# A change to a kernel

A Trainium2 kernel in Tile for eight cores. Each change is traced through the code before it is run; then its result is given, and at the end why.

## The inputs

From the reference program:

~~~python
kernel_name = 'mk_pixart_resid_d2_seqx_r8_27b010'
~~~

The reference program's inputs, by name, type and shape, before any split over the cores:

~~~text
x: bfloat16 [16, 128, 128]
ctx_1024: bfloat16 [16, 128, 128]
condB_tau: bfloat16 [16]
fside_BxS2_0: bfloat16 [16, 128]
L0_xcond_Wq: bfloat16 [128, 128]
L0_xcond_bq: bfloat16 [128]
L0_xcond_Wk: bfloat16 [128, 128]
L0_xcond_bk: bfloat16 [128]
L0_xcond_Wv: bfloat16 [128, 128]
L0_xcond_bv: bfloat16 [128]
L0_xcond_Wo: bfloat16 [128, 128]
L0_xcond_bo: bfloat16 [128]
L0_ffn_Wg: bfloat16 [128, 8]
L0_ffn_W1: bfloat16 [8, 128, 512]
L0_ffn_b1: bfloat16 [8, 512]
L0_ffn_W2: bfloat16 [8, 512, 128]
L0_ffn_b2: bfloat16 [8, 128]
L1_xcond_Wq: bfloat16 [128, 128]
L1_xcond_bq: bfloat16 [128]
L1_xcond_Wk: bfloat16 [128, 128]
L1_xcond_bk: bfloat16 [128]
L1_xcond_Wv: bfloat16 [128, 128]
L1_xcond_bv: bfloat16 [128]
L1_xcond_Wo: bfloat16 [128, 128]
L1_xcond_bo: bfloat16 [128]
L1_ffn_Wg: bfloat16 [128, 8]
L1_ffn_bg: bfloat16 [8]
L1_ffn_W1: bfloat16 [8, 128, 512]
L1_ffn_b1: bfloat16 [8, 512]
L1_ffn_W2: bfloat16 [8, 512, 128]
L1_ffn_b2: bfloat16 [8, 128]
~~~

## The kernel

This version passes the check below.

~~~python
import numpy as np
import ml_dtypes
import concourse.bass as bass
import concourse.tile as tile
from concourse import mybir
from concourse.replica_groups import get_cc_xor_peer_info
BF = mybir.dt.bfloat16
F32 = mybir.dt.float32
I32 = mybir.dt.int32
ACT = mybir.ActivationFunctionType
ALU = mybir.AluOpType
AX = mybir.AxisListType
B8 = ("core_a", "core_b", "hbm")
E = 8
POOL_RS = ("m10", "m11")
SQ8 = 1.0 / float(np.sqrt(8.0))
def input_shard_spec():
    return {
        "x": (B8, None, None),
        "ctx_1024": (B8, None, None),
        "condB_tau": (B8,),
        "fside_BxS2_0": (B8, None),
    }
SEQUENCE = [
    6, 7, 93, 94, 27, 28, 29, 30, 11, 56, 57, 58, 59, 12, 31, 32, 33, 0, 8, 13, 19, 14, 1, 20,
    15, 16, 3, 10, 34, 35, 36, 21, 22, 25, 60, 23, 26, 37, 9, 40, 61, 2, 24, 39, 38, 41, 42, 62,
    4, 5, 63, 64, 65, 66, 68, 43, 44, 45, 46, 47, 67, 17, 69, 70, 50, 51, 48, 72, 18, 53, 52, 73,
    54, 85, 74, 71, 75, 55, 96, 76, 97, 86, 79, 87, 80, 81, 98, 99, 82, 95, 83, 100, 101, 102, 84, 103,
    119, 148, 111, 149, 104, 92, 105, 106, 115, 77, 150, 151, 152, 88, 123, 49, 78, 89, 153, 116, 112, 144, 107, 154,
    155, 108, 109, 156, 113, 110, 124, 120, 132, 117, 158, 157, 159, 114, 133, 118, 163, 127, 121, 122, 90, 136, 128, 145,
    175, 129, 125, 91, 224, 225, 137, 160, 161, 162, 140, 141, 226, 130, 176, 126, 131, 134, 200, 164, 201, 192, 193, 138,
    135, 179, 139, 142, 206, 207, 143, 167, 146, 204, 205, 202, 147, 203, 171, 227, 180, 228, 168, 210, 181, 208, 209, 196,
    211, 165, 229, 166, 184, 230, 231, 169, 170, 188, 232, 233, 172, 173, 174, 234, 235, 236, 217, 177, 178, 185, 186, 189,
    182, 216, 183, 197, 237, 239, 190, 187, 191, 194, 195, 238, 198, 240, 243, 244, 199, 241, 256, 245, 242, 214, 246, 215,
    257, 258, 212, 259, 213, 247, 250, 219, 248, 260, 251, 252, 222, 249, 261, 263, 262, 264, 265, 253, 254, 255, 291, 292,
    267, 293, 294, 270, 266, 268, 272, 295, 296, 218, 297, 269, 273, 271, 298, 299, 274, 275, 276, 279, 220, 277, 278, 310,
    301, 318, 306, 280, 300, 302, 281, 282, 283, 285, 303, 286, 287, 314, 284, 304, 307, 343, 311, 308, 305, 315, 327, 312,
    335, 344, 288, 223, 345, 346, 319, 221, 322, 323, 336, 309, 316, 339, 289, 313, 347, 328, 340, 324, 317, 348, 349, 320,
    321, 325, 350, 351, 352, 358, 359, 353, 331, 354, 326, 355, 329, 330, 332, 370, 356, 357, 374, 362, 360, 361, 379, 363,
    366, 367, 375, 376, 333, 334, 364, 365, 337, 338, 371, 368, 341, 290, 395, 369, 342, 372, 373, 380, 383, 384, 377, 378,
    387, 388, 396, 381, 382, 391, 392, 385, 389, 386, 390, 397, 393, 394,
]
SECOND = {
    12, 14, 16, 33, 36, 85, 87, 92, 102, 116, 129, 154, 181, 205, 213, 265,
}
class Bank:
    def __init__(self, kind, shape, dt, name):
        self.kind, self.shape, self.dt, self.name = kind, shape, dt, name
        self.left, self.slot, self.end, self._t = 0, None, 0.0, None
    def __getitem__(self, i):
        return self._t[i]
class Op:
    def __init__(self, eng, dur, fn, deps, banks, bonus):
        self.eng, self.dur, self.fn, self.deps, self.banks, self.bonus = eng, dur, fn, deps, banks, bonus
        self.users, self.level, self.start, self.end, self.alts, self.rows, self.same = [], 0.0, None, None, [], 128, None
class Order:
    OUT = {"pe": 190.0, "act": 150.0, "dve": 140.0, "pool": 160.0, "dma": 0.0}
    SAME = {"pe": 0.0, "act": 130.0, "dve": 120.0, "pool": 60.0}
    def __init__(self, kinds, name="b"):
        self.name = name
        self.ops, self.last, self.readers, self.kinds = [], {}, {}, kinds
        self.n, self.given = 0, set()
        self.bonus = None
    def bank(self, kind, shape, dt=F32):
        self.n += 1
        return Bank(kind, shape, dt, f"{self.name}{kind}{self.n}")
    def ready(self, key, t):
        o = Op("dma", 0.0, None, [], [], 0.0)
        o.start = o.end = t
        self.last.setdefault(key, []).append(o)
    def op(self, eng, dur, fn, r=(), w=(), banks=(), alts=()):
        deps = []
        for k in list(r) + list(w):
            deps += self.last.get(k, [])
        for k in w:
            deps += self.readers.get(k, [])
        o = Op(eng, dur, fn, list(dict.fromkeys(deps)), list(banks), self.bonus)
        o.alts = list(alts)
        for d in o.deps:
            d.users.append(o)
        for k in r:
            assert k in self.last or k in self.given, k
            self.readers.setdefault(k, []).append(o)
        for k in w:
            self.last.setdefault(k, []).append(o)
            self.readers[k] = []
        for b in banks:
            b.left += 1
        self.ops.append(o)
        return o
    def order(self):
        seen, stack = set(), [(o, False) for o in self.ops]
        while stack:
            o, back = stack.pop()
            if back:
                o.lead = o.bonus if o.bonus is not None else max([u.lead for u in o.users], default=0.0)
                o.level = o.dur + max([u.level + (self.SAME[o.eng] if u.eng == o.eng else self.OUT[o.eng]) for u in o.users], default=0.0)
            elif id(o) not in seen:
                seen.add(id(o))
                stack.append((o, True))
                stack += [(u, False) for u in o.users if id(u) not in seen]
        for o in self.ops:
            o.level += o.lead
        free = {"pe": 0.0, "act": 1500.0, "dve": 800.0, "pool": 5500.0}
        slots = {k: [0.0] * n for k, n in self.kinds.items()}
        todo, done, rows = list(self.ops), [], 128
        while todo:
            cand = []
            for o in todo:
                if any(d.end is None for d in o.deps):
                    continue
                bank_t = 0.0
                for k in slots:
                    need = sum(b.slot is None and b.kind == k for b in o.banks)
                    if need:
                        bank_t = max(bank_t, (sorted(s for s in slots[k] if s is not None) + [1e18] * need)[need - 1])
                if bank_t >= 1e18:
                    continue
                pickd = None
                for eng, dur, fn in [(o.eng, o.dur, o.fn)] + o.alts:
                    t = max(free[eng], bank_t)
                    if eng == "pe" and o.rows != rows:
                        dur += 109.0
                    if eng == "pe" and t < 5000.0:
                        dur *= 1.7
                    for d in o.deps:
                        t = max(t, d.end + (self.SAME[eng] if d.eng == eng else self.OUT[d.eng]))
                    if pickd is None or t + dur < pickd[0] + pickd[2]:
                        pickd = (t, eng, dur, fn)
                cand.append((pickd, o))
            assert cand, "no instruction can be ordered"
            first = min(cand, key=lambda c: c[0][0])
            near = [c for c in cand if c[0][1] == first[0][1] and c[0][0] <= first[0][0] + 20.0]
            (t, eng, dur, fn), o = max(near, key=lambda c: c[1].level)
            for b in o.banks:
                if b.slot is None:
                    b.slot = min((s, i) for i, s in enumerate(slots[b.kind]) if s is not None)[1]
                    slots[b.kind][b.slot] = None
            rows = o.rows if eng == "pe" else rows
            o.eng, o.dur, o.fn, o.start, o.end = eng, dur, fn, t, t + dur
            free[eng] = o.end
            for b in o.banks:
                b.left -= 1
                b.end = max(b.end, o.end + self.OUT[eng])
                if b.left == 0:
                    slots[b.kind][b.slot] = b.end
            todo.remove(o)
            done.append(o)
        return done
    def placed(self, seq, second):
        free = {"pe": 0.0, "act": 1500.0, "dve": 800.0, "pool": 5500.0}
        slots, rows, done = {k: [0.0] * n for k, n in self.kinds.items()}, 128, []
        assert sorted(seq) == list(range(len(self.ops)))
        for i in seq:
            o = self.ops[i]
            if i in second:
                o.eng, o.dur, o.fn = o.alts[0]
            t = free[o.eng]
            for b in o.banks:
                if b.slot is None:
                    when, b.slot = min((s, i) for i, s in enumerate(slots[b.kind]) if s is not None)
                    slots[b.kind][b.slot] = None
                    t = max(t, when)
            if o.eng == "pe":
                o.dur += 109.0 * (o.rows != rows)
                rows = o.rows
            for d in o.deps:
                t = max(t, d.end + ((o.same or self.SAME[o.eng]) if d.eng == o.eng else self.OUT[d.eng]))
            if o.eng == "pe" and t < 5000.0:
                o.dur *= 1.7
            o.start, o.end = t, t + o.dur
            free[o.eng] = o.end
            for b in o.banks:
                b.left -= 1
                b.end = max(b.end, o.end + self.OUT[o.eng])
                if b.left == 0:
                    slots[b.kind][b.slot] = b.end
            done.append(o)
        return done
    def as_recorded(self):
        free = {k: list(range(n)) for k, n in self.kinds.items()}
        for o in self.ops:
            for b in o.banks:
                if b.slot is None:
                    b.slot = free[b.kind].pop(0)
                b.left -= 1
                if b.left == 0:
                    free[b.kind].append(b.slot)
        return self.ops
    def keep_busy(self, done, fn, start, share):
        res, end = [], start
        for o in done:
            if o.eng == "pe":
                stop = end + (o.start - 40.0 - end) * share
                while True:
                    dur = 107.0 if end < 5000.0 else 56.0
                    if end + dur > stop:
                        break
                    f = Op("pe", dur, fn, [], [], 0.0)
                    f.start, f.end = end, end + dur
                    res.append(f)
                    end += dur
                end = max(end, o.end)
            res.append(o)
        return res
def mmc(n):
    return max(25.0, 0.495 * n + 2.5)
def dps(n, ptr=0):
    return (62 + n) * 1.04 + 60 * ptr
def dsb(n, ptr=0):
    return (66 + n) * 1.04 + 60 * ptr
def aps(n, ptr=0):
    return (61 + n) * 0.833 + 93 * ptr
def asb(n, ptr=0):
    return (112 + n) * 0.833 + 93 * ptr
def kernel(tc, ins, outs):
    nc = tc.nc
    out = outs[0]
    pe, dve, act, pool, sp = nc.tensor, nc.vector, nc.scalar, nc.gpsimd, nc.sync
    tab = np.zeros((128, 132), np.float32)
    tab[:, 0:128] = np.eye(128)
    for p in range(128):
        tab[p, 128 + (p % 32) // 8] = 1.0
    tab_d = nc.inline_tensor(tab.astype(ml_dtypes.bfloat16), name="tab")
    KINDS = {"h": 4, "m": 3}
    BASE = {"h": 0, "m": 4, "fill": 7}
    S = Order(KINDS)
    with (
        tc.sbuf_pool(name="w", bufs=1) as wp,
        tc.psum_pool(name="ps", bufs=1) as ps,
        tc.tile_pool(name="dr", bufs=1, space=bass.MemoryType.DRAM) as dp,
        nc.allow_non_contiguous_dma(reason="small bias and per-key tables"),
    ):
        cnt = [0]
        kept, replay, scratch, mark = {}, {}, [], [False]
        def T(shape, dt=BF):
            key = (tuple(shape), dt)
            if key in replay and replay[key]:
                return replay[key].pop(0)
            cnt[0] += 1
            t = wp.tile(shape, dt, name=f"t{cnt[0]}")
            kept.setdefault(key, []).append(t)
            if mark[0]:
                scratch.append(t)
            return t
        KB = 1024
        hw_t, sw_t, q_t, hw_done = [190.0], [1500.0], [0.0], []
        def load(eng, key, out_, in_, nbytes):
            eng.dma_start(out=out_, in_=in_)
            x = max(7.0, nbytes / (330.0 if nbytes > 100 * KB else 180.0))
            if eng is pool:
                issue = sw_t[0]
                sw_t[0] += 520.0
            else:
                issue = hw_t[0]
                if len(hw_done) >= 8:
                    issue = max(issue, hw_done[-8])
                hw_t[0] = issue + 364.0
            st = max(issue + 1000.0, q_t[0])
            q_t[0] = st + x
            if eng is not pool:
                hw_done.append(st + x + 900.0)
            S.ready(key, st + x + 900.0)
        zero = T([128, 128])
        dve.memset(zero[:], 0.0)
        act.preload_act_table_set("natural_log_exp_and_others")
        x0, ctx, tabt = T([128, 2, 128]), T([128, 2, 128]), T([128, 132])
        ident = tabt[:, 0:128]
        WN = ("k", "q", "v", "o")
        wraw = [T([128, 4, 128]) for l in range(2)]
        tau, dlt, rows, dltb = T([128, 2]), T([128, 2]), T([128, 6, 128]), T([128, 2, 128])
        dve.memset(rows[:], 0.0)
        w1, wb, w2, wgr, wgb, b2 = {}, {}, {}, {}, {}, {}
        for l in range(2):
            w1[l], wb[l], w2[l] = T([128, E, 512]), T([128, E, 512]), T([128, E, 4, 128])
            wgr[l], wgb[l], b2[l] = T([128, E]), T([128, E]), T([128, 128])
            dve.memset(wgb[l][96:128], 0.0)
            dve.memset(wgr[l][96:128], 0.0)
            dve.memset(b2[l][:], 0.0)
        load(sp, "x0", x0[:], ins["x"].rearrange("b s d -> s b d"), 64 * KB)
        load(act, "ctx", ctx[:], ins["ctx_1024"].rearrange("b s d -> s b d"), 64 * KB)
        load(sp, "tab", tabt[:], tab_d[:], 33 * KB)
        load(act, "wr0k", wraw[0][:, 0, :], ins["L0_xcond_Wk"][:], 32 * KB)
        load(sp, "tau", tau[:], ins["condB_tau"][:].unsqueeze(0).to_broadcast([128, 2]), 4 * KB)
        load(act, "wr0q", wraw[0][:, 1, :], ins["L0_xcond_Wq"][:], 32 * KB)
        load(sp, "wr0v", wraw[0][:, 2, :], ins["L0_xcond_Wv"][:], 32 * KB)
        load(sp, "dlt", dlt[:], ins["fside_BxS2_0"].rearrange("b s -> s b"), 30 * KB)
        for i, n in enumerate(("bq", "bv", "bo")):
            load(pool, f"{n}0", rows[0:1, i, :], ins[f"L0_xcond_{n}"][:].unsqueeze(0), 256)
        load(sp, "wr0o", wraw[0][:, 3, :], ins["L0_xcond_Wo"][:], 32 * KB)
        for l in range(2):
            load(sp, f"b1{l}", w1[l][127:128], ins[f"L{l}_ffn_b1"][:].unsqueeze(0), 8 * KB)
            load(sp, f"wgr{l}", wgr[l][0:127, :], ins[f"L{l}_ffn_Wg"][0:127, :], 2 * KB)
            load(sp, f"wgb{l}", wgb[l][0:127, :], ins[f"L{l}_ffn_Wg"][127:128, :].to_broadcast([127, E]), 2 * KB)
            if l == 1:
                load(sp, "wgr1", wgr[1][127:128, :], ins["L1_ffn_bg"][:].unsqueeze(0), 16)
            if l == 1:
                load(sp, "dltb", dltb[:], ins["fside_BxS2_0"].rearrange("b s -> (b s)").unsqueeze(0).to_broadcast([128, 256]).rearrange("p (b s) -> p b s", b=2), 64 * KB)
            load(pool if l == 0 else sp, f"b2{l}", b2[l][0:E], ins[f"L{l}_ffn_b2"][:], 2 * KB)
            for up in (True, False):
                for h in range(2):
                    es = slice(4 * h, 4 * h + 4)
                    if up:
                        load(sp, f"w1{l}{h}", w1[l][0:127, es, :], ins[f"L{l}_ffn_W1"][es, 0:127].rearrange("e d f -> d e f"), 508 * KB)
                        load(sp, f"wb{l}{h}", wb[l][0:127, es, :], ins[f"L{l}_ffn_W1"][es, 127:128, :].rearrange("e d f -> d e f").to_broadcast([127, 4, 512]), 508 * KB)
                    else:
                        load(sp, f"w2{l}{h}", w2[l][:, es], ins[f"L{l}_ffn_W2"][es].rearrange("e (p c) d -> p e c d", c=4), 512 * KB)
            if l == 0:
                for i, n in enumerate(WN):
                    load(sp, f"wr1{n}", wraw[1][:, i, :], ins[f"L1_xcond_W{n}"][:], 32 * KB)
                for i, n in enumerate(("bq", "bv", "bo")):
                    load(sp, f"{n}1", rows[0:1, 3 + i, :], ins[f"L1_xcond_{n}"][:].unsqueeze(0), 256)
        ones = T([128, 128])
        epst = T([128, 1], F32)
        dve.memset(ones[:], 0.0)
        dve.memset(ones[0:1], 1.0)
        dve.memset(epst[:], 1e-5)
        half = T([128, 1], F32)
        dve.memset(half[:], -0.5)
        xnm, gbs = {}, {}
        for l in range(2):
            for t in range(2):
                xnm[l, t] = T([128, 128])
                dve.memset(xnm[l, t][:, 127:128], 1.0)
                gbs[l, t] = T([128, 128])
                pool.memset(gbs[l, t][:, E:128], 0.0)
        dltb_s, exact_bufs = None, None
        def evac(dst, src, n, half, **k):
            S.op("dve", dps(n // 2 if half else n), lambda: dve.tensor_copy(dst, src()), alts=[("act", aps(n), lambda: act.copy(dst, src()))], **k)
        exps = []
        def layernorm(tag, xk, xt, xn, w):
            st, mv, lv, rs, xnT = T([128, 6], F32), T([128, 2], F32), T([128, 1], F32), T([128, 1], F32), T([128, 128])
            S.op("dve", 202, lambda: dve.bn_stats(st[:], xt), r=xk, w=[tag + "st"])
            S.op("dve", 75, lambda: dve.bn_aggr(mv[:], st[:]), r=[tag + "st"], w=[tag + "mv"])
            if tag in POOL_RS:
                S.op("dve", 70, lambda: dve.tensor_scalar(lv[:], mv[:, 1:2], 1e-5, None, ALU.add), r=[tag + "mv"], w=[tag + "lv"])
                S.op("pool", 505, lambda: pool.tensor_tensor(rs[:], lv[:], half[:], ALU.pow), r=[tag + "lv"], w=[tag + "rs"])
            else:
                exps.append(S.op("act", 188, lambda: act.activation(lv[:], mv[:, 1:2], ACT.Ln, bias=epst[:]), r=[tag + "mv"], w=[tag + "lv"]))
                exps.append(S.op("act", 94, lambda: act.activation(rs[:], lv[:], ACT.Exp, scale=-0.5), r=[tag + "lv"], w=[tag + "rs"]))
            S.op("dve", 256, lambda: dve.tensor_scalar(xn[:, 0:w], xt[:, 0:w], mv[:, 0:1], rs[:], ALU.subtract, ALU.mult), r=xk + [tag + "rs"], w=[tag + "xn"])
            p = S.bank("m", [128, 128], BF)
            S.op("pe", mmc(128), lambda: pe.transpose(p[:], xn[:], ident), r=[tag + "xn", "tab"], w=[tag + "p"], banks=[p])
            evac(xnT[:], lambda: p[:], 128, 1, r=[tag + "p"], w=[tag + "xnT"], banks=[p])
            return tag + "xnT", xnT
        tau_s, mtau, ed = T([128, 2], F32), T([128, 2, 4], F32), T([128, 2], F32)
        S.op("dve", 70, lambda: dve.tensor_scalar(tau_s[:], tau[:], SQ8, None, ALU.mult), r=["tau"], w=["tau_s"])
        for b in range(2):
            S.op("dve", 131, lambda b=b: dve.tensor_scalar(mtau[:, b, :], tabt[:, 128:132], tau_s[:, b : b + 1], None, ALU.mult), r=["tau_s", "tab"], w=[f"mtau{b}"])
        exps.append(S.op("act", 95, lambda: act.activation(ed[:], dlt[:], ACT.Exp, scale=SQ8), r=["dlt"], w=["ed"]))
        NOK = 66
        off, okt, edlim = T([128, NOK], F32), T([128, NOK]), T([128, 2], F32)
        S.op("pool", 177, lambda: pool.tensor_scalar(edlim[:], ed[:], 1e-13, 1e13, ALU.max, ALU.min), r=["ed"], w=["edlim"])
        S.op("pool", 146, lambda: pool.tensor_tensor(off[:, 64:66], edlim[:], ed[:], ALU.subtract), r=["edlim", "ed"], w=["off"])
        ctxT = T([128, 256])
        p_ctx = S.bank("m", [128, 256], BF)
        for b in range(2):
            S.op("pe", mmc(128), lambda b=b: pe.transpose(p_ctx[:, 128 * b : 128 * b + 128], ctx[:, b, :], ident), r=["ctx", "tab"], w=["ctxp"], banks=[p_ctx])
        evac(ctxT[:], lambda: p_ctx[:], 256, 1, r=["ctxp"], w=["ctxT"], banks=[p_ctx])
        wT = [T([128, 4, 128]) for l in range(2)]
        kz = T([128, 2, 2, 4, 128])
        vA = T([128, 2, 2, 16, 9])
        for l in range(2):
            S.op("dve", 100, lambda l=l: dve.tensor_copy(vA[:, l, :, :, 8], ed[:].unsqueeze(2).to_broadcast([128, 2, 16])), r=["ed"], w=[f"va{l}o"])
        def attn_weights(l):
            S.bonus = None
            for i, n in enumerate(WN):
                p = S.bank("m", [128, 128], BF)
                S.op("pe", mmc(128), lambda p=p, i=i: pe.transpose(p[:], wraw[l][:, i, :], ident), r=[f"wr{l}{n}", "tab"], w=[f"wtp{l}{n}"], banks=[p])
                evac(wT[l][:, i, :], lambda p=p: p[:], 128, 1, r=[f"wtp{l}{n}"], w=[f"wt{l}{n}"], banks=[p])
        def keys_values(l, exact=False):
            for b in range(2):
                p = S.bank("m", [128, 128])
                if not exact:
                    S.op("pe", mmc(128), lambda p=p, b=b: pe.matmul(p[:], wT[l][:, 0, :], ctxT[:, 128 * b : 128 * b + 128], start=True, stop=True), r=[f"wt{l}k", "ctxT"], w=[f"kp{l}{b}"], banks=[p])
                    def by_act(p=p, b=b):
                        for j in range(4):
                            act.activation(kz[:, l, b, j, :], p[:], ACT.Copy, scale=mtau[:, b, j : j + 1])
                    S.op("dve", 602, lambda p=p, b=b: dve.tensor_tensor(kz[:, l, b], p[:].unsqueeze(1).to_broadcast([128, 4, 128]), mtau[:, b, :].unsqueeze(2).to_broadcast([128, 4, 128]), ALU.mult), r=[f"kp{l}{b}", f"mtau{b}"], w=[f"kz{l}{b}"], banks=[p], alts=[("act", 4 * aps(128, 1), by_act)])
                pv = S.bank("m", [128, 128])
                def vmm(pv=pv, b=b):
                    pe.matmul(pv[:], ones[:], rows[:, 3 * l + 1, :], start=True, stop=False)
                    pe.matmul(pv[:], ctxT[:, 128 * b : 128 * b + 128], wT[l][:, 2, :], start=False, stop=True)
                S.op("pe", 2 * mmc(128), vmm, r=[f"wt{l}v", "ctxT", f"bv{l}"], w=[f"vp{l}{b}"], banks=[pv])
                if exact:
                    S.op("act", 251, lambda pv=pv, b=b: act.copy(vA[:, l, b, :, 0:8], pv[:].rearrange("k (h e) -> k h e", e=8)), r=[f"vp{l}{b}"], w=[f"va{l}{b}"], banks=[pv])
                    continue
                S.op("act", 251, lambda pv=pv, b=b: act.activation(vA[:, l, b, :, 0:8], pv[:].rearrange("k (h e) -> k h e", e=8), ACT.Copy, scale=ed[:, b : b + 1]), r=[f"vp{l}{b}", "ed"], w=[f"va{l}{b}"], banks=[pv])
        LEAD = 2500.0
        def attention(l, b, xk, xin, xout, xok, exact=False):
            tag, mark[0] = f"a{l}{b}", True
            S.bonus = LEAD * (1 - b)
            xn = T([128, 128])
            nk, xnT = layernorm(tag, xk, xin, xn, 128)
            q = S.bank("m", [128, 128])
            S.op("pe", mmc(128), lambda: pe.matmul(q[:], rows[:, 3 * l, :], ones[:], start=True, stop=False), r=[f"bq{l}"], w=[tag + "q0"], banks=[q])
            S.op("pe", mmc(128), lambda: pe.matmul(q[:], wT[l][:, 1, :], xnT[:], start=False, stop=True), r=[f"wt{l}q", nk, tag + "q0"], w=[tag + "q"], banks=[q])
            qT, pT = T([128, 128]), T([128, 4, 4, 128])
            evac(qT[:], lambda: q[:], 128, 0, r=[tag + "q"], w=[tag + "qT"], banks=[q])
            scs = [S.bank("h", [128, 4, 128]) for g in range(4)]
            o = S.bank("m", [128, 16, 9])
            def score(gs):
                for j in range(4):
                    for g in gs:
                        r = slice(32 * g, 32 * g + 32)
                        kk = kz[r, l, b, j, :]
                        pe.matmul(scs[g][:, j, :], qT[r, :] if exact else kk, kk if exact else qT[r, :], start=True, stop=True, skip_group_check=True)
            for gs in ((0, 1), (2, 3)):
                S.op("pe", 4 * mmc(128), lambda gs=gs: score(gs), r=[tag + "qT", f"kz{l}{b}"], w=[f"{tag}s{g}" for g in gs], banks=[scs[g] for g in gs]).rows = 32
            for g in range(4):
                if exact:
                    raw, cen, mx, ex = exact_bufs[g % 2]
                    S.op("dve", 600, lambda g=g, raw=raw: dve.tensor_tensor(raw[:], scs[g][:], dltb_s[:, b : b + 1, :].to_broadcast([128, 4, 128]), ALU.add), r=[f"{tag}s{g}", "dltb_s"], w=[f"{tag}raw{g}"], banks=[scs[g]])
                    S.op("dve", 600, lambda raw=raw, mx=mx: dve.reduce_max(mx[:], raw[:], axis=AX.X), r=[f"{tag}raw{g}"], w=[f"{tag}mx{g}"])
                    S.op("dve", 600, lambda raw=raw, cen=cen, mx=mx: dve.tensor_tensor(cen[:], raw[:], mx[:].unsqueeze(2).to_broadcast([128, 4, 128]), ALU.subtract), r=[f"{tag}raw{g}", f"{tag}mx{g}"], w=[f"{tag}cen{g}"])
                    exps.append(S.op("act", 478, lambda cen=cen, ex=ex: act.activation(ex[:], cen[:], ACT.Exp), r=[f"{tag}cen{g}"], w=[f"{tag}ex{g}"]))
                    tp = S.bank("m", [128, 4, 128], BF)
                    def flip(tp=tp, ex=ex):
                        for j in range(4):
                            pe.transpose(tp[:, j, :], ex[:, j, :], ident)
                    S.op("pe", 4 * 66, flip, r=[f"{tag}ex{g}"], w=[f"{tag}tp{g}"], banks=[tp])
                    S.op("act", 478, lambda g=g, tp=tp: act.copy(pT[:, g], tp[:]), r=[f"{tag}tp{g}"], w=[f"{tag}p{g}"], banks=[tp])
                else:
                    exps.append(S.op("act", 478, lambda g=g: act.activation(pT[:, g], scs[g][:], ACT.Exp), r=[f"{tag}s{g}"], w=[f"{tag}p{g}"], banks=[scs[g]]))
            for g in range(4):
                def pv(g=g):
                    for j in range(4):
                        h = 4 * g + j
                        pe.matmul(o[:, h, :], pT[:, g, j, :], vA[:, l, b, h, :], start=True, stop=True, skip_group_check=True)
                S.op("pe", 4 * 26, pv, r=[f"{tag}p{g}", f"va{l}{b}", f"va{l}o"], w=[tag + "o"], banks=[o])
            rd, ao, aoT = T([128, 16, 1], F32), T([128, 16, 8]), T([128, 128])
            S.op("dve", 165, lambda: dve.reciprocal(rd[:], o[:, :, 8:9]), r=[tag + "o"], w=[tag + "rd"], banks=[o])
            if not exact:
                lim, at = T([128, 16], F32), 16 * (2 * l + b)
                S.op("pool", 212, lambda: pool.tensor_scalar(lim[:], rd[:, :, 0], 1e-30, 1e15, ALU.max, ALU.min), r=[tag + "rd"], w=[tag + "lim"])
                S.op("pool", 176, lambda: pool.tensor_tensor(off[:, at : at + 16], lim[:], rd[:, :, 0], ALU.subtract), r=[tag + "lim", tag + "rd"], w=["off"])
            S.op("dve", 202, lambda: dve.tensor_tensor(ao[:], o[:, :, 0:8], rd[:].to_broadcast([128, 16, 8]), ALU.mult), r=[tag + "o", tag + "rd"], w=[tag + "ao"], banks=[o])
            p = S.bank("m", [128, 128], BF)
            S.op("pe", mmc(128), lambda: pe.transpose(p[:], ao[:].rearrange("q h e -> q (h e)"), ident), r=[tag + "ao"], w=[tag + "aop"], banks=[p])
            evac(aoT[:], lambda: p[:], 128, 1, r=[tag + "aop"], w=[tag + "aoT"], banks=[p])
            r = S.bank("m", [128, 128])
            S.op("pe", mmc(128), lambda: pe.matmul(r[:], ones[:], rows[:, 3 * l + 2, :], start=True, stop=False), r=[f"bo{l}", tag + "ao"], w=[tag + "r0"], banks=[r])
            S.op("pe", mmc(128), lambda: pe.matmul(r[:], aoT[:], wT[l][:, 3, :], start=False, stop=True), r=[tag + "aoT", f"wt{l}o", tag + "r0"], w=[tag + "r"], banks=[r])
            S.op("dve", 202, lambda: dve.tensor_tensor(xout, r[:], xin, ALU.add), r=[tag + "r"] + xk, w=[xok], banks=[r])
            mark[0] = False
        wg = {}
        def expert_weights(l):
            S.bonus = None
            for e in range(E):
                def sub(eng, e=e):
                    eng.tensor_tensor(w1[l][0:127, e], w1[l][0:127, e], wb[l][0:127, e], ALU.subtract)
                S.op("pool", 1105, lambda f=sub: f(pool), r=[f"w1{l}{e // 4}", f"wb{l}{e // 4}"], w=[f"we{l}{e}"], alts=[("dve", dsb(256), lambda f=sub: f(dve))] if l == 0 else [])
            wgf = T([128, E], F32)
            wg[l] = T([128, 2, E])
            S.op("pool", 155, lambda: pool.tensor_tensor(wgf[:], wgr[l][:], wgb[l][:], ALU.subtract), r=[f"wgr{l}", f"wgb{l}"], w=[f"wgf{l}"])
            S.op("pool", 130, lambda: pool.tensor_copy(wg[l][:, 0, :], wgf[:]), r=[f"wgf{l}"], w=[f"wgh{l}"])
            S.op("pool", 155, lambda: pool.tensor_tensor(wg[l][:, 1, :], wgf[:], wg[l][:, 0, :], ALU.subtract), r=[f"wgf{l}", f"wgh{l}"], w=[f"wg{l}"])
        def moe(l, t, xk, xin, xout, xok):
            tag, mark[0] = f"m{l}{t}", True
            S.bonus = LEAD * (1 - t)
            nk, xnT = layernorm(tag, xk, xin, xnm[l, t], 127)
            lg = S.bank("m", [128, E])
            def router():
                pe.matmul(lg[:], xnT[:], wg[l][:, 0, :], start=True, stop=False)
                pe.matmul(lg[:], xnT[:], wg[l][:, 1, :], start=False, stop=True)
            S.op("pe", 50, router, r=[nk, f"wg{l}"], w=[tag + "lg"], banks=[lg])
            top, sm, z, u, g0, gat = T([128, 8], F32), T([128, 1], F32), T([128, E], F32), T([128, E], F32), T([128, E], F32), T([128, E], F32)
            gb, gT = gbs[l, t], T([128, 128])
            S.op("dve", 73, lambda: dve.max(top[:], lg[:]), r=[tag + "lg"], w=[tag + "top"], banks=[lg])
            S.op("dve", 69, lambda: dve.tensor_tensor(sm[:], top[:, 0:1], top[:, 1:2], ALU.add), r=[tag + "top"], w=[tag + "sm"])
            S.op("dve", 133, lambda: dve.tensor_scalar(z[:], lg[:], top[:, 1:2], None, ALU.max), r=[tag + "top", tag + "lg"], w=[tag + "z"], banks=[lg])
            if l == 0:
                exps.append(S.op("act", 193, lambda: act.activation(u[:], z[:], ACT.Exp, scale=-2.0, bias=sm[:]), r=[tag + "z", tag + "sm"], w=[tag + "u"]))
                u1 = T([128, E], F32)
                S.op("dve", 73, lambda: dve.tensor_scalar(u1[:], u[:], 1.0, 1e30, ALU.add, ALU.min), r=[tag + "u"], w=[tag + "u1"])
                S.op("dve", 119, lambda: dve.reciprocal(g0[:], u1[:]), r=[tag + "u1"], w=[tag + "g0"])
            else:
                sm2 = T([128, 1], F32)
                S.op("dve", 69, lambda: dve.tensor_scalar(sm2[:], sm[:], -0.5, None, ALU.mult), r=[tag + "sm"], w=[tag + "sm2"])
                S.op("act", 193, lambda: act.activation(u[:], z[:], ACT.Tanh, bias=sm2[:]), r=[tag + "z", tag + "sm2", "gelu"], w=[tag + "u"])
                S.op("dve", 73, lambda: dve.tensor_scalar(g0[:], u[:], 0.5, 0.5, ALU.mult, ALU.add), r=[tag + "u"], w=[tag + "g0"])
            S.op("dve", 138, lambda: dve.scalar_tensor_tensor(gat[:], lg[:], top[:, 1:2], g0[:], ALU.is_ge, ALU.mult), r=[tag + "lg", tag + "top", tag + "g0"], w=[tag + "gat"], banks=[lg])
            w1v = w1[l][:].rearrange("d e (p c) -> d e c p", c=4)
            prev = [xk, xin]
            for e in range(E):
                h = S.bank("h", [128, 4, 128])
                hT = T([128, 4, 128])
                he, ye = f"{tag}h{e}", f"{tag}y{e}"
                def up(h=h, e=e):
                    for c in range(4):
                        pe.matmul(h[:, c, :], w1v[:, e, c, :], xnT[:], start=True, stop=True, skip_group_check=True)
                S.op("pe", 4 * mmc(128), up, r=[nk, f"we{l}{e}", f"b1{l}"], w=[he], banks=[h])
                if l == 1:
                    S.op("act", 478, lambda h=h, hT=hT: act.activation(hT[:], h[:], ACT.Gelu), r=[he, "gelu"], w=[he + "T"], banks=[h])
                else:
                    S.op("act", 478, lambda h=h, hT=hT: act.activation(hT[:], h[:], ACT.Relu), r=[he], w=[he + "T"], banks=[h], alts=[("dve", 598, lambda h=h, hT=hT: dve.tensor_scalar(hT[:], h[:], 0.0, None, ALU.max))])
                y = S.bank("m", [128, 128])
                def down(y=y, hT=hT, e=e):
                    for c in range(4):
                        pe.matmul(y[:], hT[:, c, :], w2[l][:, e, c, :], start=(c == 0), stop=(c == 3), skip_group_check=True)
                S.op("pe", 4 * mmc(128), down, r=[he + "T", f"w2{l}{e // 4}"], w=[ye], banks=[y])
                last = e == E - 1
                acc = None if last else T([128, 128], F32)
                dst = xout if last else acc[:]
                S.op("dve", 263, lambda dst=dst, y=y, e=e, pv=prev[1]: dve.scalar_tensor_tensor(dst, y[:], gat[:, e : e + 1], pv, ALU.mult, ALU.add), r=prev[0] + [ye, tag + "gat"], w=[xok if last else ye + "a"], banks=[y]).same = 200.0
                prev = [[ye + "a"], dst]
                if e == 3:
                    S.op("dve", 73, lambda: dve.tensor_copy(gb[:, 0:E], gat[:]), r=[tag + "gat"], w=[tag + "gb"])
                    gp = S.bank("m", [128, 128], BF)
                    S.op("pe", mmc(128), lambda: pe.transpose(gp[:], gb[:], ident), r=[tag + "gb"], w=[tag + "gp"], banks=[gp])
                    evac(gT[:], lambda: gp[:], 128, 1, r=[tag + "gp"], w=[tag + "gT"], banks=[gp])
                    bp = S.bank("m", [128, 128])
                    S.op("pe", mmc(128), lambda: pe.matmul(bp[:], gT[:], b2[l][:], start=True, stop=True), r=[tag + "gT", f"b2{l}"], w=[tag + "bp"], banks=[bp])
                    nx = T([128, 128], F32)
                    S.op("dve", 202, lambda nx=nx, pv=prev[1]: dve.tensor_tensor(nx[:], bp[:], pv, ALU.add), r=prev[0] + [tag + "bp"], w=[tag + "nx"], banks=[bp])
                    prev = [[tag + "nx"], nx[:]]
            mark[0] = False
        x1, x2, x3 = [[T([128, 128], F32) for t in range(2)] for i in (1, 2, 3)]
        x4 = [T([128, 128]) for t in range(2)]
        onesc, cnts, bad = T([128, 128]), T([128, 1], F32), T([128, 1], I32)
        bads, worst = T([128, 8, 1], I32), T([128, 1], I32)
        again = T([128, 8, 128])
        dve.memset(onesc[:], 1.0)
        flag = []
        def network(exact):
            del exps[:]
            if not exact:
                attn_weights(0)
            keys_values(0, exact)
            for t in range(2):
                attention(0, t, ["x0"], x0[:, t, :], x1[t][:], f"x1{t}", exact)
            if not exact:
                expert_weights(0)
            for t in range(2):
                moe(0, t, [f"x1{t}"], x1[t][:], x2[t][:], f"x2{t}")
            if not exact:
                attn_weights(1)
            keys_values(1, exact)
            if not exact:
                expert_weights(1)
            for t in range(2):
                attention(1, t, [f"x2{t}"], x2[t][:], x3[t][:], f"x3{t}", exact)
            S.ready("gelu", 0.0)
            S.bonus = None
            pre = S.op("act", 1283, lambda: act.preload_act_table_set("gelu_and_others"), w=["gelu"])
            if not exact:
                S.bonus = 1e5
                p = S.bank("m", [128, NOK])
                S.op("dve", 130, lambda: dve.tensor_scalar(okt[:], off[:], 0.0, None, ALU.is_equal), r=["off"], w=["okt"])
                S.op("pe", 50, lambda: pe.matmul(p[:], onesc[:], okt[:], start=True, stop=True), r=["okt"], w=["okp"], banks=[p])
                S.op("dve", 130, lambda: dve.reduce_sum(cnts[:], p[:], axis=AX.X), r=["okp"], w=["cnts"], banks=[p])
                S.op("dve", 70, lambda: dve.tensor_scalar(bad[:], cnts[:], -1.0, float(128 * NOK), ALU.mult, ALU.add), r=["cnts"], w=["bad"])
                S.op("pool", 1000, lambda: cc.remote_dma_broadcast_einops(bads[:], bad[:], remote_sem=cc.sems[2], repeat="R p f -> S p R f"), r=["bad"], w=["sent"])
                S.bonus = None
            for t in range(2):
                moe(1, t, [f"x3{t}"], x3[t][:], x4[t][:], f"x4{t}")
            if not exact:
                S.bonus = 1e6
                S.op("pool", 2500, lambda: cc.wait_inc(cc.sems[2], 16, acquire=[bads[:]]), r=["sent", "m11rs"], w=["bads"])
                S.op("dve", 430, lambda: dve.reduce_max(worst[:], bads[:, :, 0], axis=AX.X), r=["bads"], w=["worst"])
                S.op("pe", 300, lambda: flag.append(nc.values_load(worst[0:1], min_val=0, max_val=128 * NOK)), r=["worst"], w=["flag"])
                S.bonus = None
            for o_ in exps:
                pre.deps.append(o_)
                o_.users.append(pre)
        def emit(order):
            for o_ in order:
                for b in o_.banks:
                    if b._t is None:
                        b._t = ps.tile(b.shape, b.dt, name=b.name, offset=2048 * (BASE[b.kind] + b.slot))
                o_.fn()
        network(False)
        every = [dp.tile([8, 128, 128], BF, name=f"every{t}", addr_space="Local") for t in range(2)]
        ahead = dp.tile([8, 128, 1], I32, name="ahead", addr_space="Local")
        for t in range(2):
            sp.dma_start(out=every[t][:].rearrange("b s d -> (b s d)").rearrange("(p c) -> p c", p=128), in_=w2[1][:, 0:2].rearrange("p e c d -> p (e c d)"))
        fill_t = ps.tile([128, 512], F32, name="fill", offset=2048 * BASE["fill"])
        def fill():
            pe.matmul(fill_t[:, 0:128], zero[:], zero[:], start=True, stop=True)
        def fallback():
            nonlocal S, dltb_s, exact_bufs
            with tc.If(flag[0] > 0):
                S = Order(KINDS, "f")
                S.given = {"x0", "tab", "ctxT", "dltb", *(f"{k}{l}" for l in range(2) for k in ("bq", "bv", "bo", "wg", "b1", "b2")), *(f"wt{l}{n}" for l in range(2) for n in WN), *(f"we{l}{e}" for l in range(2) for e in range(E)), *(f"w2{l}{h}" for l in range(2) for h in range(2)), *(f"kz{l}{b}" for l in range(2) for b in range(2))}
                for key, ts in kept.items():
                    replay[key] = [t_ for t_ in ts if t_ in scratch]
                dltb_s = T([128, 2, 128], F32)
                exact_bufs = [(T([128, 4, 128], F32), T([128, 4, 128], F32), T([128, 4], F32), T([128, 4, 128])) for i in range(2)]
                S.op("dve", 300, lambda: dve.tensor_scalar(dltb_s[:], dltb[:], SQ8, None, ALU.mult), r=["dltb"], w=["dltb_s"])
                for l in range(2):
                    S.op("dve", 100, lambda l=l: dve.memset(vA[:, l, :, :, 8], 1.0), w=[f"va{l}o"])
                act.preload_act_table_set("natural_log_exp_and_others")
                network(True)
                emit(S.as_recorded())
                cc.remote_dma_broadcast_einops(again[:], x4[0][:], remote_sem=cc.sems[3], repeat="R p f -> S p R f")
                cc.wait_inc(cc.sems[3], 16, acquire=[again[:]])
                sp.dma_start(out=out.rearrange("(r t) s d -> t s r d", t=2)[0], in_=again[:])
        def exchange(cc, t, sem, first):
            for arm in tc.SwitchCoreId([mybir.EngineType.Pool]):
                rank = arm.logical % 8
                route = [get_cc_xor_peer_info(arm.logical - rank + r, r, node_id_4=arm.node_id_4) for r in range(8)]
                if rank:
                    to = route[rank]
                    if not first:
                        cc.remote_dma(ahead[rank], bad[:], remote_sem=sem, pid=to.peer_pid, routing_id=to.peer_routing_id, dma_engine_mask=to.peer_dma_mask)
                    cc.remote_dma(every[t][rank], x4[t][:], remote_sem=sem, pid=to.peer_pid, routing_id=to.peer_routing_id, dma_engine_mask=to.peer_dma_mask)
                else:
                    if first:
                        cc.wait_entry_barrier(synchronizes=[every[0][:], every[1][:]])
                    arrivals = sum(bin(route[r].peer_dma_mask).count("1") for r in range(1, 8))
                    cc.wait_inc(sem, arrivals if first else 2 * arrivals, acquire=[every[t][:]] if first else [every[t][:], ahead[:]])
            rows_of = out.rearrange("(r t) s d -> t r s d", t=2)[t]
            act.dma_start(out=rows_of[0], in_=x4[t][:])
            sp.dma_start(out=rows_of[1:8], in_=every[t][1:8])
        order = S.keep_busy(S.placed(SEQUENCE, SECOND), fill, 500.0, 1.0)
        first_send = next(i for i, o_ in enumerate(order) if o_ in S.last["sent"])
        with tc.manual_schedule():
            emit(order[:first_send])
        with tc.collective(replica_groups=[list(range(8))], shared_outs=[every[0][:], every[1][:], ahead[:], bads[:], again[:]], sems=4) as cc:
            with tc.manual_schedule():
                emit(order[first_send:])
            exchange(cc, 0, cc.sems[0], True)
            fallback()
            exchange(cc, 1, cc.sems[1], False)
~~~

## The check

Each version is built for the chip and then run in the instruction-level simulator with its race detector on. The run must end, and the outputs must be finite and agree with the reference within bounds. A version can fail by a data race, a semaphore race, a deadlock, NaN or inf, wrong values, a read of memory that it has not written, or a refusal by the build. The simulator fills memory that was never written with NaN and refuses most reads of bytes that still belong to an earlier tile. Tile gives a tile its slot at its first write; tiles of one tag take their slots in the order in which the code first writes them, while other ready work may be reordered; a deadlock over slots is found when the kernel is built. The race detector takes semaphore waits and drains, with what follows from them, as order. Queue order serves between TensorE's matmuls and transposes, except in the row-tile case below; on another engine it does not order a compute instruction's write after an earlier compute instruction's read, whatever the distance. It also counts as data races, when nothing orders them, two engines on one PSUM bank and 32-partition quadrant, reads included; two matmuls from different row tiles of one tiling mode into one bank and quadrant; and two Pool instructions in which different Q7 cores both read or both write the same 16 partitions, the cores being counted from each operand's start partition. A wait on an engine's compute instruction covers its earlier compute instructions. Most reads of SBUF or PSUM bytes last written under another tensor's name are refused, padding included.

## Change 1, to the kernel above

~~~diff
--- before.py
+++ after.py
@@ -22,26 +22,26 @@
         "fside_BxS2_0": (B8, None),
     }
 SEQUENCE = [
-    6, 7, 93, 94, 27, 28, 29, 30, 11, 56, 57, 58, 59, 12, 31, 32, 33, 0, 8, 13, 19, 14, 1, 20,
-    15, 16, 3, 10, 34, 35, 36, 21, 22, 25, 60, 23, 26, 37, 9, 40, 61, 2, 24, 39, 38, 41, 42, 62,
-    4, 5, 63, 64, 65, 66, 68, 43, 44, 45, 46, 47, 67, 17, 69, 70, 50, 51, 48, 72, 18, 53, 52, 73,
-    54, 85, 74, 71, 75, 55, 96, 76, 97, 86, 79, 87, 80, 81, 98, 99, 82, 95, 83, 100, 101, 102, 84, 103,
-    119, 148, 111, 149, 104, 92, 105, 106, 115, 77, 150, 151, 152, 88, 123, 49, 78, 89, 153, 116, 112, 144, 107, 154,
-    155, 108, 109, 156, 113, 110, 124, 120, 132, 117, 158, 157, 159, 114, 133, 118, 163, 127, 121, 122, 90, 136, 128, 145,
-    175, 129, 125, 91, 224, 225, 137, 160, 161, 162, 140, 141, 226, 130, 176, 126, 131, 134, 200, 164, 201, 192, 193, 138,
-    135, 179, 139, 142, 206, 207, 143, 167, 146, 204, 205, 202, 147, 203, 171, 227, 180, 228, 168, 210, 181, 208, 209, 196,
-    211, 165, 229, 166, 184, 230, 231, 169, 170, 188, 232, 233, 172, 173, 174, 234, 235, 236, 217, 177, 178, 185, 186, 189,
-    182, 216, 183, 197, 237, 239, 190, 187, 191, 194, 195, 238, 198, 240, 243, 244, 199, 241, 256, 245, 242, 214, 246, 215,
-    257, 258, 212, 259, 213, 247, 250, 219, 248, 260, 251, 252, 222, 249, 261, 263, 262, 264, 265, 253, 254, 255, 291, 292,
-    267, 293, 294, 270, 266, 268, 272, 295, 296, 218, 297, 269, 273, 271, 298, 299, 274, 275, 276, 279, 220, 277, 278, 310,
-    301, 318, 306, 280, 300, 302, 281, 282, 283, 285, 303, 286, 287, 314, 284, 304, 307, 343, 311, 308, 305, 315, 327, 312,
-    335, 344, 288, 223, 345, 346, 319, 221, 322, 323, 336, 309, 316, 339, 289, 313, 347, 328, 340, 324, 317, 348, 349, 320,
-    321, 325, 350, 351, 352, 358, 359, 353, 331, 354, 326, 355, 329, 330, 332, 370, 356, 357, 374, 362, 360, 361, 379, 363,
-    366, 367, 375, 376, 333, 334, 364, 365, 337, 338, 371, 368, 341, 290, 395, 369, 342, 372, 373, 380, 383, 384, 377, 378,
-    387, 388, 396, 381, 382, 391, 392, 385, 389, 386, 390, 397, 393, 394,
+    27, 28, 6, 7, 56, 57, 29, 30, 58, 8, 11, 59, 31, 0, 1, 2, 12, 13, 32, 14, 33, 19, 60, 20,
+    15, 34, 3, 9, 10, 16, 35, 36, 25, 26, 61, 62, 21, 22, 93, 94, 95, 37, 39, 63, 64, 23, 40, 17,
+    38, 41, 43, 44, 42, 65, 24, 66, 68, 45, 46, 47, 18, 50, 69, 67, 72, 4, 51, 52, 53, 70, 54, 55,
+    71, 96, 73, 5, 74, 75, 76, 97, 98, 79, 48, 99, 88, 82, 80, 81, 83, 87, 77, 100, 86, 85, 101, 102,
+    84, 148, 111, 112, 103, 104, 149, 106, 105, 150, 151, 115, 123, 90, 136, 152, 107, 108, 109, 110, 119, 153, 124, 113,
+    154, 89, 132, 116, 127, 114, 155, 156, 157, 158, 120, 117, 133, 49, 118, 163, 78, 128, 159, 137, 121, 91, 167, 92,
+    125, 129, 130, 122, 140, 224, 225, 226, 160, 134, 126, 164, 161, 141, 131, 144, 145, 162, 138, 202, 135, 139, 203, 142,
+    168, 143, 171, 172, 165, 166, 146, 147, 204, 205, 200, 175, 179, 169, 188, 201, 227, 208, 184, 180, 228, 170, 176, 229,
+    218, 230, 209, 181, 231, 173, 174, 177, 185, 210, 211, 196, 232, 192, 182, 234, 233, 178, 235, 236, 186, 183, 187, 189,
+    190, 191, 237, 193, 194, 197, 239, 240, 198, 238, 241, 214, 216, 195, 199, 256, 257, 243, 244, 242, 245, 206, 207, 246,
+    212, 258, 247, 259, 260, 261, 250, 215, 263, 251, 248, 213, 262, 264, 253, 252, 254, 265, 266, 219, 268, 269, 217, 267,
+    270, 255, 291, 292, 293, 294, 221, 272, 295, 296, 297, 273, 274, 271, 275, 276, 298, 306, 318, 279, 299, 300, 220, 280,
+    281, 302, 285, 307, 301, 277, 331, 282, 283, 284, 343, 303, 304, 310, 311, 314, 308, 344, 345, 305, 322, 312, 222, 327,
+    323, 315, 316, 319, 324, 328, 335, 336, 309, 346, 347, 348, 249, 278, 313, 286, 320, 349, 317, 325, 287, 358, 288, 289,
+    332, 359, 350, 351, 321, 352, 353, 354, 355, 362, 363, 326, 356, 357, 223, 339, 329, 330, 366, 367, 340, 374, 360, 370,
+    361, 333, 371, 334, 379, 375, 376, 364, 365, 337, 338, 368, 369, 341, 342, 290, 395, 372, 383, 377, 387, 380, 381, 373,
+    378, 391, 384, 385, 388, 389, 396, 397, 392, 393, 382, 386, 390, 394,
 ]
 SECOND = {
-    12, 14, 16, 33, 36, 85, 87, 92, 102, 116, 129, 154, 181, 205, 213, 265,
+    12, 14, 16, 33, 36, 81, 85, 87, 90, 181, 201, 205, 213, 265, 324,
 }
 class Bank:
     def __init__(self, kind, shape, dt, name):
@@ -187,19 +187,32 @@
                 if b.left == 0:
                     free[b.kind].append(b.slot)
         return self.ops
-    def keep_busy(self, done, fn, start, share):
+    def keep_busy(self, done, fn, start):
+        held = {}
+        for o in done:
+            for b in o.banks:
+                at = held.setdefault((b.kind, b.slot), [])
+                if not at or at[-1][2] is not b:
+                    if all(x[2] is not b for x in at):
+                        at.append((o.start, b.end, b))
         res, end = [], start
-        for o in done:
+        for o in sorted(done, key=lambda o: o.start):
             if o.eng == "pe":
-                stop = end + (o.start - 40.0 - end) * share
-                while True:
-                    dur = 107.0 if end < 5000.0 else 56.0
-                    if end + dur > stop:
-                        break
-                    f = Op("pe", dur, fn, [], [], 0.0)
-                    f.start, f.end = end, end + dur
-                    res.append(f)
-                    end += dur
+                stop, dur = o.start - 40.0, 107.0 if end < 5000.0 else 66.0
+                n = int((stop - end) / dur)
+                if n > 0:
+                    free = []
+                    for kind, num in self.kinds.items():
+                        for slot in range(num):
+                            at = held.get((kind, slot), [])
+                            before = max([e for t, e, b in at if t < o.start], default=0.0)
+                            if before <= max(end - 200.0, 0.0):
+                                free.append((before, kind, slot))
+                    if free:
+                        before, kind, slot = min(free)
+                        f = Op("pe", n * dur, lambda kind=kind, slot=slot, n=n: fn(kind, slot, n), [], [], 0.0)
+                        f.start, f.end = end, end + n * dur
+                        res.append(f)
                 end = max(end, o.end)
             res.append(o)
         return res
@@ -222,8 +235,8 @@
     for p in range(128):
         tab[p, 128 + (p % 32) // 8] = 1.0
     tab_d = nc.inline_tensor(tab.astype(ml_dtypes.bfloat16), name="tab")
-    KINDS = {"h": 4, "m": 3}
-    BASE = {"h": 0, "m": 4, "fill": 7}
+    KINDS = {"h": 4, "m": 4}
+    BASE = {"h": 0, "m": 4}
     S = Order(KINDS)
     with (
         tc.sbuf_pool(name="w", bufs=1) as wp,
@@ -574,9 +587,11 @@
         ahead = dp.tile([8, 128, 1], I32, name="ahead", addr_space="Local")
         for t in range(2):
             sp.dma_start(out=every[t][:].rearrange("b s d -> (b s d)").rearrange("(p c) -> p c", p=128), in_=w2[1][:, 0:2].rearrange("p e c d -> p (e c d)"))
-        fill_t = ps.tile([128, 512], F32, name="fill", offset=2048 * BASE["fill"])
-        def fill():
-            pe.matmul(fill_t[:, 0:128], zero[:], zero[:], start=True, stop=True)
+        fills = []
+        def fill(kind, slot, n):
+            fills.append(ps.tile([128, 128], F32, name=f"fill{len(fills)}", offset=2048 * (BASE[kind] + slot)))
+            for i in range(n):
+                pe.matmul(fills[-1][:], zero[:], zero[:], start=True, stop=True)
         def fallback():
             nonlocal S, dltb_s, exact_bufs
             with tc.If(flag[0] > 0):
@@ -612,7 +627,7 @@
             rows_of = out.rearrange("(r t) s d -> t r s d", t=2)[t]
             act.dma_start(out=rows_of[0], in_=x4[t][:])
             sp.dma_start(out=rows_of[1:8], in_=every[t][1:8])
-        order = S.keep_busy(S.placed(SEQUENCE, SECOND), fill, 500.0, 1.0)
+        order = S.keep_busy(S.placed(SEQUENCE, SECOND), fill, 500.0)
         first_send = next(i for i, o_ in enumerate(order) if o_ in S.last["sent"])
         with tc.manual_schedule():
             emit(order[:first_send])
~~~

### Trace

1. Hunks in diff order.
 - `SEQUENCE` is a new order of the same 398 op numbers.
 - `SECOND` drops 92, 102, 116, 129 and 154 and adds 81, 90, 201 and 324.
 - `keep_busy` loses `share`, walks `sorted(done, key=lambda o: o.start)`, and puts each filler burst in a PSUM slot judged idle.
 - `KINDS` gives "m" 4 slots (banks 4 to 7); `BASE` loses "fill".
 - `fill` now makes one `ps.tile` per burst, and the call drops its last argument.

2. Op numbering, from `network(False)`. Ops 0–10 are the prologue, 11–18 `attn_weights(0)`, 19–26 `keys_values(0)`, 27–55 and 56–84 attention (29 each), 85–95 `expert_weights(0)`, 96–147 and 148–199 moe (52 each). Then 200–207, 208–215, 216–226, 227–255, 256–284, 285 the gelu preload, 286–290 ok count and send, 291–342, 343–394, 395–397. Total 398, as the assert in `placed` needs.

3. Is every `SECOND` entry backed by an alternative (`o.alts[0]`)?
 - 12, 14, 16, 33, 36, 81, 181, 201, 205, 265 and 324 are `evac` ops.
 - 85, 87 and 90 are layer-0 expert subtractions with a DVE form.
 - 213 is the `kz` op with `by_act`.
 - 324 runs a plain copy on ACT near the gelu preload; the Trainium skill's ScalarE activation page says cheap functions such as copy are in every set. All legal.

4. Is the new order topological? If a dependency came later, `d.end` would be None and the build would stop.
 - First attention: 20 (kz) comes before 37, with mtau 1, 2 earlier; 22 precedes 43; 18 precedes 54.
 - moe 0: 85 before 111, 86 before 115, 87 before 119, 88 before 123, 89 before 132, "90, 136", 91 before 140, 92 before 144, 95 before 103.
 - The accumulation chain runs 114, 118, 122, 126, 131, 135, 139, 143, 147.
 - Layer 1: 201 before 208, 203 before 235, 209 before 237, 213 before 266, 219 before 318, 221 before 331, "222, 327 … 335", "223, 339".
 - `off` writers 5, 49, 78, 249, 278 all precede 286.
 - The preload 285 follows exps 258, 259 and 268–271, and precedes 303 and 307.
 - Tail: 346 (m11rs), then 290, 395, 396, 397. No inversion turns up.

5. Does "h" ever need a fifth slot? `min(...)` over no free slot would raise.
 - 37 takes two, 39 and 40 free them, 38 takes two, 41 and 42 free them; 66 and 67 go likewise.
 - In moe 0: 111(1), 112(0), 115(1), 123(2), 136(3), 119(4), 124(3), 132(4), 116(3).
 - Later, 192 and 196 are held when 237 takes two: 4. Then 193, 197, 239 and 240 bring it to 0.
 - Layer 1: 306, 318, 307, 331, 310, 311, 314, 327 gives 4 at 327, then 315 frees one. Never five.

6. Does "m" fit four? Start: 17 with 64's bank and 23 gives 3; 43 (`o`) makes 4; 65 frees one.
 - Middle: lg of 155, 128, 121, 125 gives 4; 129 frees, 130 makes 4, 122 frees, 134 makes 4, 126 frees.
 - Later: 214, `o` of 243, 212 and 261 give 4; 250 and 215 free, 263 and 251 make 4, 213 frees.
 - Near the end: 312, 323, 316 with 308 still open give 4; 324 frees. It fits, exactly, which accounts for bank 7 being handed over.

7. Does sorting by start break emission order? `placed` sets `t` at least `d.end` plus a nonnegative gap, durations are positive, and each engine's `free` grows. So a dependency starts strictly before its user, and engine order is kept. For slot reuse, `t = max(t, when)` with `when` equal to the prior bank's `b.end`, past its last op's start. Hence the new tile's first write is emitted after the old tile's last reader. Emission order is consistent across engines, so no cycle arises from it.

8. Can a filler tile land on a live bank? `before = max([e for t, e, b in at if t < o.start])` covers every bank opened earlier in start order, with final `b.end`; banks are opened only by PE ops. The test `before <= max(end - 200.0, 0.0)` puts each such bank's last op before this position. A bank opened by `o` itself is emitted after the filler. So live ranges in emission do not overlap, even for q0/q pairs, whose bank's `b.end` runs to the evac.

9. Is the filler ordered against the bank's former reader on ACT or DVE? The model time is only a guess, but the fill is a tracked tile at an explicit offset, by the same `ps.tile(..., offset=...)` route as the banks. The dependency on the old tile's readers is generated, whatever the real timing. The next occupant is written first by PE, after the filler in the same queue.

10. Could leftover filler data or bits reach a result? Each next user opens with `start=True` or a transpose. The Trainium skill's PSUM page has the first matmul clear the bits and overwrite. Readers cover only written parts: lg all 8 columns, `o` all 144, okp 66. The fillers multiply `zero`, which is memset. Filler matmuls use all 128 rows, so they are not row tiles of the 32-row mode, and they hold a different bank from open score groups.

11. Loop details: `lambda kind=kind, slot=slot, n=n` binds values. `n` fillers of [128, 128] fp32 are 512 bytes, within a bank. Names `fill0`, `fill1`, … are distinct.

12. Split and fallback. `first_send` finds 290 in the new list; 395–397 depend on it, so they land inside the collective. `as_recorded` with four "m" slots only has more room, and bank 7 has no permanent tenant now. `values_load` follows 396, and pool sends 290 before waiting in 395, on every core alike.

13. Weighing: no fault found. The riskiest new access is the filler write into a bank recently read by ACT or DVE; it closes by `before <= max(end - 200.0, 0.0)` together with the tracked `ps.tile`. What remains is unseen behaviour of many short offset tiles that are never read. The forecast is a pass.

Verdict before the run: it passes the check (chance of passing: 84 in 100).

### Result

The version passed the check.

## Why change 1 passed

A near version deadlocked:

~~~text
concourse.bass_interp.DeadlockException: Deadlock detected!
Tile fill4_524 (needed by I-525, InstMatmult from kernel.py::594) is waiting for a slot of tag 'offset=8192 bytes=2048 bufs=1 align_bytes=32' of pool 'ps' (bufs=1); all of that tag's slots are held by bm16_517.
If the tiles on a line above must be live at the same time, raise bufs= for their tag or give some of them another tag.
If tiles on the same bytes must be live at the same time, give one of them other bytes, for example with offset= or a larger ring window.
Core 0, ins I-526, InstMatmult from kernel.py::594 deadlocked waiting for instruction I-525, InstMatmult from kernel.py::594 to start in instruction I-526
[cut]
~~~

From that version to this one:

~~~diff
--- before.py
+++ after.py
@@ -206,5 +206,5 @@
                         for slot in range(num):
                             at = held.get((kind, slot), [])
-                            before = max([e for t, e, b in at if t < o.start and b not in o.banks], default=0.0)
+                            before = max([e for t, e, b in at if t < o.start], default=0.0)
                             if before <= max(end - 200.0, 0.0):
                                 free.append((before, kind, slot))
~~~

The easiest place to break is a filler burst put before a later op of a group already open in a bank, since `fill` makes a new tile at that bank's offset. The line that keeps it right is `before = max([e for t, e, b in at if t < o.start], default=0.0)`. For an op that continues a bank, that bank has an earlier start and a final `b.end` that lies after the op, so `before <= max(end - 200.0, 0.0)` rejects the slot.

The near version added `b not in o.banks`, which hid exactly that bank. Its message puts `fill4_524` on `offset=8192`, which is 2048 × 4, slot 0 of "m", held by `bm16_517`. Counting `S.bank` calls, number 16 is `o` of the first attention, shared by four `pv` ops. The near version's test skips only banks in `o.banks`, and the only PE ops that use this bank are the four `pv` ops; the bank was already held, so the burst stood before one of the last three. The filler then waits for the bank's release, while the release needs the later `pv` and the DVE reads of `o`, which follow the filler in the fixed order. The message names the filler and the holder; which of those three `pv` ops it was is not shown.

The rule comes from the message: tiles of one size on one offset, with `bufs=1`, share one slot.

On a chip. No chip run of this version is shown, and a pass in the simulator leaves that open.

The trace in hindsight. One clause is false, and the verdict does not turn on it: step 12 has Pool "waiting in 395". `cc.wait_inc` there only declares the count to come; it executes nothing and holds no engine. What waits is the DVE read of `bads` in 396, and `values_load` follows that. Step 8 decided it: it ran the `before` test on a bank opened earlier and used again by the op itself, "even for q0/q pairs, whose bank's `b.end` runs to the evac". The near version failed on the same kind of bank, the four-op `o` rather than `q`. The op numbering, the alternatives in `SECOND` and the maximum of four for both "h" and "m" recount as stated; step 6 leaves out two more moments at four: when 234 opens a bank while those of 177, 232 and 182 are still open, and 233 then frees one; and when 393 opens a bank while those of 381, 385 and 389 are still open, and 382 then frees one. The result settles the doubt in step 13 about "many short offset tiles that are never read", and step 9's reliance on Tile ordering the filler after the bank's former reader, which rested on builder behaviour outside the printed code.

To carry over. When filler work is placed in PSUM banks judged idle, check the idle test for a bank that the next op itself continues: a multi-op group must still count as holding its bank.
